# A change to a kernel

A Trainium2 kernel in raw Bass. Each change is traced through the code before it is run; then its result is given, and at the end why.

## The inputs

From the reference program:

~~~python
kernel_name = 'mk_recurrent_d2_jaxref_r8_63f2a5'
~~~

The reference program's inputs, by name, type and shape:

~~~text
L0_attn_x: float32 [2, 1024, 512]
L0_attn_Wq: float32 [512, 16, 32]
L0_attn_bq: float32 [16, 32]
L0_attn_Wk: float32 [512, 16, 8]
L0_attn_bk: float32 [16, 8]
L0_attn_Wv: float32 [512, 16, 8]
L0_attn_bv: float32 [16, 8]
L0_ffn_gate_w: float32 [513, 3]
L0_ffn_gate_b: float32 [3]
L0_ffn_w1: float32 [3, 512, 512]
L0_ffn_b1: float32 [3, 512]
L0_ffn_w2: float32 [3, 512, 512]
L0_ffn_b2: float32 [3, 512]
L1_attn_Wq: float32 [512, 512]
L1_attn_Wk: float32 [128, 512]
L1_attn_Wv: float32 [128, 512]
L1_attn_Wo: float32 [512, 512]
L1_ffn_qweight_gu: uint32 [64, 2752]
L1_ffn_qzeros_gu: uint32 [4, 344]
L1_ffn_scales_gu: float32 [4, 2752]
L1_ffn_g_idx_gu: int32 [512]
L1_ffn_qweight_down: uint32 [172, 512]
L1_ffn_qzeros_down: uint32 [10, 64]
L1_ffn_scales_down: float32 [10, 512]
L1_ffn_g_idx_down: int32 [1376]
~~~

## The kernel

This version passes the check below. Parts that the changes do not touch are left out, as marked.

~~~python
from contextlib import ExitStack
import concourse.bass as bass
from concourse import mybir
F32 = mybir.dt.float32
F32R = mybir.dt.float32r
U32 = mybir.dt.uint32
I32 = mybir.dt.int32
ALU = mybir.AluOpType
ACT = mybir.ActivationFunctionType
AX = mybir.AxisListType
P = 128
B, T, E = 2, 1024, 512
TOKENS = B * T
TILES = TOKENS // P
# ... lines 15 to 17 left out
KT = E // P
D, H, HKV = 16, 32, 8
G = H // HKV
EXPERTS = 3
EPS = 1e-5
QKV = 3 * D * HKV + EXPERTS + 1
NB = D * HKV
# ... lines 25 to 31 left out
def layer0(nc, x, Wq, bq, Wk, bk, Wv, bv, gate_w, gate_b, w1, b1, w2, b2, ident_d, strength_d, x1_d):
    with ExitStack() as ctx:
        def sb(name, shape, dt=F32):
            return ctx.enter_context(nc.sbuf_tensor(name, shape, dt))
        def sem(name):
            return ctx.enter_context(nc.semaphore(name))
        SL, UB, WB, AB = 2, 3, 3, 3
        NF = SL * KT
        BT = TILES // B
        QB = 3 * NB
        BR = 32 + EXPERTS
        w1h, w1l = sb("w1h", [P, SL, KT, E], F32R), sb("w1l", [P, SL, KT, E], F32R)
        w2h, w2l = sb("w2h", [P, SL, KT, E], F32R), sb("w2l", [P, SL, KT, E], F32R)
        wst = sb("wst", [P, WB, KT, E])
        w3h, w3l = sb("w3h", [P, KT, QKV], F32R), sb("w3l", [P, KT, QKV], F32R)
        b2r = sb("b2r", [BR, E], F32R)
        b2on = sb("b2on", [BR, B, SL, P], F32R)
        b1_sb, b1m = sb("b1_sb", [P, EXPERTS, KT]), sb("b1m", [P, B, SL, 2, KT])
        ident, ones = sb("ident", [P, P]), sb("ones", [P, P])
        mean_var, stats = sb("mean_var", [P, TILES, 2]), sb("stats", [P, TILES, 6])
        nmean, rstd, nmr = sb("nmean", [P, TILES]), sb("rstd", [P, TILES]), sb("nmr", [P, TILES])
        neg_half, veps = sb("neg_half", [P, TILES]), sb("veps", [P, TILES])
        abs_sum, strength, weighed = sb("abs_sum", [P, TILES]), sb("strength", [P, 2, TILES]), sb("weighed", [P, 2, TILES])
        bias_row = sb("bias_row", [P, B, QKV])
        lrow = sb("lrow", [1, B, 3 * EXPERTS])
        means, ratio = sb("means", [P, 2]), sb("ratio", [P, 1])
        logits0, ge, rank = sb("logits0", [P, EXPERTS]), sb("ge", [P, EXPERTS]), sb("rank", [P, EXPERTS])
        sel = sb("sel", [P, 2, EXPERTS])
        msk, oh = sb("msk", [P, B, SL, 2]), sb("oh", [P, B, SL, EXPERTS])
        idx = sb("idx", [1, B, SL], I32)
        prods, sel_slot = sb("prods", [P, 2, SL, EXPERTS]), sb("sel_slot", [P, B, 2, SL])
        em, emo, msel = sb("em", [BR, EXPERTS]), sb("emo", [BR, SL, EXPERTS]), sb("msel", [BR, SL])
        xb = sb("xb", [P, UB, TPC, E])
        xn = sb("xn", [P, 2, E])
        xth, xtl = sb("xth", [P, KT, CH], F32R), sb("xtl", [P, KT, CH], F32R)
        t0 = sb("t0", [P, 2, CH])
        ah, al = sb("ah", [P, AB, CH], F32R), sb("al", [P, AB, CH], F32R)
        qkv = sb("qkv", [P, TPC, QKV])
        moe = sb("moe", [P, TPC, E])
        pa, pb = sb("pa", [P, D, D, HKV]), sb("pb", [P, D, HKV, D])
        sc, at = sb("sc", [P, D, D]), sb("at", [P, D, D])
        so = sb("so", [P, D, HKV])
        s_sb = sb("s_sb", [P, TPC, D, HKV])
        gl, gexp = sb("gl", [P, TPC, EXPERTS]), sb("gexp", [P, TPC, EXPERTS])
        gt = sb("gt", [P, 6, TPC])
        coef, coef2 = sb("coef", [P, TPC, SL]), sb("coef2", [P, TPC, SL])
        bank = ctx.enter_context(nc.psum_tensor("bank", [P, 8, 512], F32))
        smax = bank[:, 1, 0:D]
        rsum = bank[:, 1, D:3 * D].rearrange("p (u d) -> p u d", u=2)
        b2f = t0[0:BR, 0]
        qst, w3f = wst[:, WB - 1], flat(wst[:, 1])[:, 0:KT * QKV].rearrange("p (k q) -> p k q", k=KT)
        pa_row = pa[:, :, :, :].rearrange("p a b c -> p (a b c)")
        gwr, junk = pa_row[0:1, 0:E * EXPERTS], pa_row[0:1, E * EXPERTS:(E + 1) * EXPERTS + E - EXPERTS]
# ... lines 85 to 90 stand in the diff
        xout = [sem(f"xout{u}") for u in range(UB)]
        w_in = [sem(f"w_in{u}") for u in range(WB)]
        qkv_in, ident_in, row_in, small_in = sem("qkv_in"), sem("ident_in"), sem("row_in"), sem("small_in")
        consts, mean_done, rstd_done, abs_done = sem("consts"), sem("mean_done"), sem("rstd_done"), sem("abs_done")
        q_summed, w3_hi, w3_lo = sem("q_summed"), sem("w3_hi"), sem("w3_lo")
        row_ready, row_ps, x0_ready, lrow_ready, lrow_ps = (sem(n) for n in ("row_ready", "row_ps", "x0_ready", "lrow_ready", "lrow_ps"))
        weighed_done, ratio_ps, routed, masked = (sem(n) for n in ("weighed_done", "ratio_ps", "routed", "masked"))
        hi_done, w1_ready, w2_ready = sem("hi_done"), sem("w1_ready"), sem("w2_ready")
        xn_ready, tp_ready, xth_ready, xtl_ready = sem("xn_ready"), sem("tp_ready"), sem("xth_ready"), sem("xtl_ready")
        qkv_ps, qkv_ready = sem("qkv_ps"), sem("qkv_ready")
        p1_done, redA, sc_ready, exp_done, p2_done, redB = (sem(n) for n in ("p1_done", "redA", "sc_ready", "exp_done", "p2_done", "redB"))
        gl_ready, gexp_ready, coef_ready = sem("gl_ready"), sem("gexp_ready"), sem("coef_ready")
        f1_ps, act_ready, sum_ready, split_ready = (sem(n) for n in ("f1_ps", "act_ready", "sum_ready", "split_ready"))
        f2_step, moe_first, moe_ready = sem("f2_step"), sem("moe_first"), sem("moe_ready")
        gate_ready, x1_ready = sem("gate_ready"), sem("x1_ready")
        x1v = x1_d.rearrange("(c t p) e -> p c t e", p=P, t=TPC)
        xv = x.rearrange("b (c t p) e -> p (b c) t e", p=P, t=TPC)
        def piece(c):
            return (xb[:, 0], xb[:, 1], xb[:, 2], moe[:, :, :])[c]
        def piece_in(c):
            return (xin[0], xin[1], xin[2], x3_in)[c]
        def turn_bank(t):
            return bank[:, (0, 2, 0, 3)[t]]
        def project_bank(t):
            return bank[:, (0, 2, 3, 0)[t]]
        def router_bank(b):
            return bank[:, (5, 0)[b]]
        block = ctx.enter_context(nc.Block())
        @block.sync
        def _(sp):
            for c in range(2):
                sp.dma_start(xb[:, c], xv[:, c]).then_inc(xin[c], 16)
            sp.dma_start(qst, Wq.rearrange("(k p) d h -> p k (d h)", p=P)).then_inc(qkv_in, 16)
            sp.dma_start(w3f[:, :, NB:2 * NB], Wk.rearrange("(k p) d h -> p k (d h)", p=P)).then_inc(qkv_in, 16)
            sp.dma_start(w3f[:, :, 2 * NB:3 * NB], Wv.rearrange("(k p) d h -> p k (d h)", p=P)).then_inc(qkv_in, 16)
# ... lines 126 to 131 stand in the diff
            sp.wait_ge(routed, 1)
            first = [sp.value_load(idx[0:1, 0, s:s + 1], min_val=0, max_val=EXPERTS - 1) for s in range(SL)]
            weights(0, first[0])
            sp.wait_ge(w3_lo, 1)
            weights(1, first[0])
            weights(2, first[1])
            sp.wait_ge(w1_ready, 1)
            weights(3, first[1])
            sp.wait_ge(routed, 2)
            second = [sp.value_load(idx[0:1, 1, s:s + 1], min_val=0, max_val=EXPERTS - 1) for s in range(SL)]
            sp.wait_ge(w2_ready, 1)
            weights(4, second[0])
            sp.wait_ge(w1_ready, 2)
            weights(5, second[0])
            sp.wait_ge(w2_ready, 2)
            weights(6, second[1])
            for c in range(CHUNKS):
                u = c % UB
                sp.wait_ge(x1_ready, (c + 1) * TPC)
                sp.dma_start(x1v[:, c], xb[:, u]).then_inc(xout[u], 16)
                if c == 0:
                    sp.wait_ge(xout[0], 16)
                    sp.dma_start(xb[:, 0], xv[:, UB]).then_inc(xin[0], 16)
                    sp.wait_ge(w1_ready, 3)
                    weights(7, second[1])
            sp.wait_ge(xout[0], 32)
            sp.wait_ge(xout[1], 16)
            sp.wait_ge(xout[2], 16)
        @block.gpsimd
        def _(pool):
            pool.memset(ones[:, :], 1.0)
            pool.memset(neg_half[:, :], -0.5)
            pool.memset(w3f[:, :, QKV - 1:QKV], 0.0)
            pool.memset(bias_row[:, :, QKV - 1:QKV], 0.0)
            pool.memset(oh[:, :, :, :], 0.0)
            pool.drain().then_inc(consts, 1)
            def scales(c):
                tiles = slice(c * TPC, c * TPC + TPC)
                pool.wait_ge(mean_done, c + 1)
                pool.tensor_scalar(veps[:, tiles], mean_var[:, tiles, 1], EPS, None, ALU.add)
                pool.drain()
                pool.tensor_tensor(rstd[:, tiles], veps[:, tiles], neg_half[:, tiles], ALU.pow)
                pool.drain()
                pool.tensor_tensor(nmr[:, tiles], nmean[:, tiles], rstd[:, tiles], ALU.mult).then_inc(rstd_done, 1)
            def low_part_w2(n):
                pool.wait_ge(hi_done, n + 1)
                s = n % 4 // 2
                pool.tensor_tensor(w2l[:, s], wst[:, n % WB], w2h[:, s].bitcast(F32), ALU.subtract).then_inc(w2_ready, 1)
            def scores(c, t):
                i = c * TPC + t
                pool.wait_ge(qkv_ready, i + 1)
                if i > 0:
                    pool.wait_ge(redA, i)
                q = qkv[:, t, 0:NB].rearrange("p (d o h) -> p d o h", o=1, h=HKV).broadcast_to([P, D, D, HKV])
                k = qkv[:, t, NB:2 * NB].rearrange("p (o e h) -> p o e h", o=1, h=HKV).broadcast_to([P, D, D, HKV])
                pool.tensor_tensor(pa[:, :, :, :], q, k, ALU.mult).then_inc(p1_done, 1)
            def mix(c, t):
                i = c * TPC + t
                pool.wait_ge(exp_done, i + 1)
# ... lines 191 to 202 stand in the diff
            scores(0, 0)
            low_part_w2(1)
            scales(3)
            pool.wait_ge(abs_done, 3 * TPC)
            for c in range(CHUNKS):
                if c > 0:
                    scores(c, 0)
                for t in range(TPC):
                    if t + 1 < TPC:
                        scores(c, t + 1)
                    mix(c, t)
                    if t == 0 and c % 2 == 0:
                        low_part_w2(4 * (c // 2) + 3)
                if c == 1:
                    low_part_w2(5)
        @block.scalar
        def _(act):
            act.dma_start(ident[:, :], ident_d).then_inc(ident_in, 16)
            act.dma_start(gwr, gate_w[0:E].rearrange("(o a) e -> o (a e)", o=1)).then_inc(row_in, 16)
            act.dma_start(bqr, bq.rearrange("(o d) h -> o (d h)", o=1)).then_inc(row_in, 16)
            act.dma_start(brow[:, NB:2 * NB], bk.rearrange("(o d) h -> o (d h)", o=1)).then_inc(row_in, 16)
            act.dma_start(brow[:, 2 * NB:3 * NB], bv.rearrange("(o d) h -> o (d h)", o=1)).then_inc(row_in, 16)
            for b in range(B):
                act.dma_start(lrow[:, b, EXPERTS:2 * EXPERTS], gate_w[E:E + 1]).then_inc(row_in, 16)
                act.dma_start(lrow[:, b, 2 * EXPERTS:], gate_b.rearrange("(o e) -> o e", o=1)).then_inc(row_in, 16)
            act.dma_start(strength[:, :, :], strength_d).then_inc(small_in, 16)
            act.wait_ge(consts, 1)
            act.activation(weighed[:, 0, 0:1], neg_half[:, 0:1], ACT.Abs)
            def magnitudes(c):
                act.wait_ge(piece_in(c), 16)
                act.wait_ge(mean_done, c + 1)
                for t in range(TPC):
                    k = c * TPC + t
                    if c < 2 and t % 2 == 0:
                        act.drain()
                    to = (bank[:, 6 + t % 2], bank[:, 6 + t % 2], magnitude[:, t], moe[:, t])[c]
                    act.activation(to, piece(c)[:, t], ACT.Abs, bias=nmean[:, k:k + 1],
                                   accum_out=abs_sum[:, k:k + 1]).then_inc(abs_done, 1)
            def first_token(b):
                k = b * BT
                act.wait_ge(rstd_done, 2 * b + 1)
                if b > 0:
                    act.wait_ge(lrow_ready, b)
                act.activation(x0n, piece(2 * b)[0:1, 0], ACT.Identity, bias=nmr[0:1, k:k + 1],
                               scale=rstd[0:1, k:k + 1]).then_inc(x0_ready, 1)
            def normalize(c, t):
                k = c * TPC + t
                if t == 0:
                    act.wait_ge(xin[c % UB], 16 * (c // UB + 1))
                    act.wait_ge(rstd_done, c + 1)
                if k >= 2:
                    act.wait_ge(tp_ready, k - 1)
                act.activation(xn[:, t % 2], xb[:, c % UB, t], ACT.Identity, bias=nmr[:, k:k + 1],
                               scale=rstd[:, k:k + 1]).then_inc(xn_ready, 1)
            def high_part_x(c, t):
                if c > 0 and t == 0:
                    act.wait_ge(f1_ps, c * NF)
                act.wait_ge(tp_ready, c * TPC + t + 1)
                act.activation(xth[:, :, t * P:t * P + P], turn_bank(t).rearrange("p (k q) -> p k q", k=KT),
                               ACT.Copy).then_inc(xth_ready, 1)
            def high_part_w(n):
                s = n % 4 // 2
                act.wait_ge(w_in[n % WB], 16 * (n // WB + 1))
                if n >= 4:
                    last = NF + s * KT + KT
                    act.wait_ge((f1_ps, f2_step)[n % 2], last)
                act.activation((w1h, w2h)[n % 2][:, s], wst[:, n % WB], ACT.Copy).then_inc(hi_done, 1)
            def functions(c, m):
                g, b, s, n = c * NF + m, c // 2, m // KT, m % KT
                act.wait_ge(f1_ps, g + 1)
                if g >= 2:
                    act.wait_ge(sum_ready, g - 1)
                for i, f in enumerate((ACT.Tanh, (ACT.Silu, ACT.Gelu)[s])):
                    to = (t0[:, m % 2], bank[:, 2 + m % 2])[i]
                    mm = act.activation(to, bank[:, 2 + m % 2], f, bias=b1m[:, b, s, i, n:n + 1], scale=msk[:, b, s, i:i + 1])
                mm.then_inc(act_ready, 1)
            def gate_silu(c, t):
                act.wait_ge(moe_ready, c * TPC + t + 1)
                if c + 1 < CHUNKS:
                    act.wait_ge(qkv_ready, (c + 2) * TPC)
                if t >= 1:
                    act.wait_ge(x1_ready, c * TPC + t)
                act.activation(bank[:, 0], moe[:, t], ACT.Silu).then_inc(gate_ready, 1)
            def exponentials(c, t):
                i = c * TPC + t
                act.wait_ge(sc_ready, i + 1)
                if i > 0:
                    act.wait_ge(p2_done, i)
                act.activation(at[:, :, :], sc[:, :, :], ACT.Exp, scale=D ** -0.5).then_inc(exp_done, 1)
            def first_slot(c):
                act.wait_ge(f2_step, c * NF + KT)
                act.wait_ge(coef_ready, c + 1)
                for t in range(TPC):
                    act.activation(moe[:, t], bank[:, 4 + t], ACT.Copy, scale=coef[:, t, 0:1]).then_inc(moe_first, 1)
            magnitudes(0)
            first_token(0)
            magnitudes(1)
            normalize(0, 0)
# ... lines 301 to 316 stand in the diff
            magnitudes(2)
            for c in range(CHUNKS):
                for m in range(NF):
                    if m == 0:
                        act.wait_ge(masked, 2 + c // 2)
                    functions(c, m)
                    if m == 5:
                        first_slot(c)
                    if c == 0 and m in (0, 1):
                        high_part_w(2 + m)
                    if c == 0 and m == 2:
                        magnitudes(3)
                    if c == 1 and m in (4, 6):
                        high_part_w(4 + (m - 4) // 2)
                    if c == 2 and m in (0, 1):
                        high_part_w(6 + m)
                    if c > 0 and m < TPC:
                        gate_silu(c - 1, m)
                    if m == 1:
                        act.wait_ge(gl_ready, c + 1)
                        act.activation(gexp[:, :, :], gl[:, :, :], ACT.Exp).then_inc(gexp_ready, 1)
                        exponentials(c, 0)
                    if m in (2, 4, 6):
                        exponentials(c, m // 2)
                    if c + 1 < CHUNKS and m in (5, 6):
                        normalize(c + 1, m - 5)
                if c + 1 < CHUNKS:
                    high_part_x(c + 1, 0)
                    normalize(c + 1, 2)
                    high_part_x(c + 1, 1)
                    normalize(c + 1, 3)
                    high_part_x(c + 1, 2)
                    high_part_x(c + 1, 3)
            for t in range(TPC):
                gate_silu(CHUNKS - 1, t)
        @block.vector
        def _(dve):
            def statistics(c):
                tiles = range(c * TPC, c * TPC + TPC)
                dve.wait_ge(piece_in(c), 16)
                for t in tiles:
                    dve.bn_stats(stats[:, t], piece(c)[:, t - c * TPC])
# ... lines 359 to 364 left out
            def low_part_x(c, t):
                dve.wait_ge(xth_ready, c * TPC + t + 1)
                dve.tensor_tensor(xtl[:, :, t * P:t * P + P], turn_bank(t).rearrange("p (k q) -> p k q", k=KT),
                                  xth[:, :, t * P:t * P + P].bitcast(F32), ALU.subtract).then_inc(xtl_ready, 1)
            def low_part_w1(n):
                dve.wait_ge(hi_done, n + 1)
                s = n % 4 // 2
                dve.tensor_tensor(w1l[:, s], wst[:, n % WB], w1h[:, s].bitcast(F32), ALU.subtract).then_inc(w1_ready, 1)
            def token_logits(b):
                gview = gwr.rearrange("p (a e) -> p e a", e=EXPERTS)
                dve.wait_ge(x0_ready, b + 1)
                for e in range(EXPERTS):
# ... lines 377 to 379 left out
            def weigh(b):
# ... lines 381 to 385 left out
                for k in range(2):
                    dve.tensor_tensor(weighed[:, k, tiles], strength[:, k, tiles], abs_sum[:, tiles], ALU.mult)
                dve.drain().then_inc(weighed_done, 1)
            def route(b):
# ... lines 390 to 392 left out
                dve.tensor_copy(logits0[:, :], at_bank[:, 2 * BT:2 * BT + EXPERTS])
                dve.tensor_copy(ge[:, :], at_bank[:, 2 * BT + 2 * EXPERTS:2 * BT + 3 * EXPERTS])
# ... lines 395 to 402 left out
                gates = bias_row[:, b, QB:QB + EXPERTS]
                dve.scalar_tensor_tensor(out=gates, in0=at_bank[:, 2 * BT + EXPERTS:2 * BT + 2 * EXPERTS],
# ... lines 405 to 412 left out
                dve.tensor_tensor(rank[:, 1:2], ge[:, 0:1], ge[:, 2:3], ALU.subtract)
# ... lines 414 to 424 left out
            def masks(b):
# ... lines 426 to 432 left out
                for s, e in enumerate((2, 1)):
                    dve.tensor_scalar(b1m[:, b, s, 0], b1_sb[:, 0], msk[:, b, s, 0:1], None, ALU.mult)
                    dve.tensor_scalar(b1m[:, b, s, 1], b1_sb[:, e], msk[:, b, s, 1:2], None, ALU.mult)
                dve.drain()
                for i in range(2):
                    dve.tensor_tensor(prods[:, i], oh[:, b], sel[:, i:i + 1].broadcast_to([P, SL, EXPERTS]), ALU.mult)
                dve.tensor_tensor(emo[:, :, :], oh[0:BR, b], em[:, :].rearrange("p (o e) -> p o e", o=1).broadcast_to([BR, SL, EXPERTS]),
# ... lines 440 to 444 left out
                for s in range(SL):
                    dve.tensor_scalar(b2on[:, b, s], ones[0:BR, :], msel[:, s:s + 1], None, ALU.mult)
                dve.drain().then_inc(masked, 1)
            def projected(c, t):
                i = c * TPC + t
                dve.wait_ge(qkv_ps, i + 1)
                dve.tensor_tensor(qkv[:, t], project_bank(t)[:, 0:QKV], bias_row[:, c // 2], ALU.add).then_inc(qkv_ready, 1)
            def scores(c, t):
# ... lines 453 to 457 left out
                dve.tensor_tensor(sc[:, :, :], sc[:, :, :], smax.rearrange("p (d o) -> p d o", o=1).broadcast_to([P, D, D]),
                                  ALU.subtract).then_inc(sc_ready, 1)
# ... lines 460 to 464 left out
            def mix(c, t):
# ... lines 466 to 468 left out
                dve.tensor_tensor(s_sb[:, t], so[:, :, :], rsum[:, t % 2].rearrange("p (d o) -> p d o", o=1).broadcast_to([P, D, HKV]),
                                  ALU.mult)
            def gate_shift(c):
                lg = qkv[:, :, QB:QB + EXPERTS]
                dve.tensor_reduce(gt[:, 0], lg, AX.X, ALU.max)
                dve.drain()
                dve.tensor_tensor(gl[:, :, :], lg, gt[:, 0].rearrange("p (t o) -> p t o", o=1).broadcast_to([P, TPC, EXPERTS]),
                                  ALU.subtract).then_inc(gl_ready, 1)
            def gate(c):
# ... lines 478 to 480 left out
                dve.tensor_tensor(gt[:, 1], gexp[:, :, 0], gexp[:, :, 1], ALU.max)
                dve.tensor_tensor(gt[:, 2], gexp[:, :, 0], gexp[:, :, 1], ALU.min)
                dve.drain()
                dve.tensor_tensor(gt[:, 3], gt[:, 1], gexp[:, :, 2], ALU.min)
                dve.tensor_tensor(gt[:, 4], gt[:, 1], gexp[:, :, 2], ALU.max)
                dve.drain()
                dve.tensor_tensor(gt[:, 5], gt[:, 3], gt[:, 2], ALU.max)
                dve.scalar_tensor_tensor(out=gt[:, 0], in0=gt[:, 0], scalar=1e-8, in1=gt[:, 4], op0=ALU.mult, op1=ALU.add)
                dve.drain()
                dve.tensor_tensor(gt[:, 0], gt[:, 0], gt[:, 5], ALU.add)
                dve.drain()
                dve.reciprocal(gt[:, 1], gt[:, 0])
                dve.drain()
                dve.tensor_tensor(gt[:, 4], gt[:, 4], gt[:, 1], ALU.mult)
                dve.tensor_tensor(gt[:, 5], gt[:, 5], gt[:, 1], ALU.mult)
                dve.drain()
                for i, dst in enumerate((coef, coef2)):
                    val = gt[:, 4 + i].rearrange("p (t o) -> p t o", o=1).broadcast_to([P, TPC, SL])
                    dve.tensor_tensor(dst[:, :, :], val, sel_slot[:, b, i:i + 1].broadcast_to([P, TPC, SL]), ALU.mult)
                dve.drain()
                dve.tensor_tensor(coef[:, :, :], coef[:, :, :], coef2[:, :, :], ALU.add).then_inc(coef_ready, 1)
            def sum_functions(c, m):
                dve.wait_ge(act_ready, c * NF + m + 1)
                dve.tensor_tensor(bank[:, 2 + m % 2], bank[:, 2 + m % 2], t0[:, m % 2], ALU.add).then_inc(sum_ready, 1)
            def low_part_a(c, m):
                g = c * NF + m
                if g >= AB:
                    dve.wait_ge(f2_step, g - AB + 1)
                dve.drain()
                dve.tensor_copy(ah[:, g % AB], bank[:, 2 + m % 2])
                dve.drain()
                dve.tensor_tensor(al[:, g % AB], bank[:, 2 + m % 2], ah[:, g % AB].bitcast(F32), ALU.subtract).then_inc(split_ready, 1)
            def second_slot(c):
                dve.wait_ge(moe_first, (c + 1) * TPC)
                dve.wait_ge(f2_step, (c + 1) * NF)
                for t in range(TPC):
                    dve.scalar_tensor_tensor(out=moe[:, t], in0=bank[:, 4 + t], scalar=coef[:, t, 1:2],
                                             in1=moe[:, t], op0=ALU.mult, op1=ALU.add).then_inc(moe_ready, 1)
            def finish(c, t):
                dve.wait_ge(gate_ready, c * TPC + t + 1)
                m4 = bank[:, 0].rearrange("p (a g) -> p a g", g=G)
                s4 = s_sb[:, t].rearrange("p d (h o) -> p (d h) o", o=1).broadcast_to([P, NB, G])
                dve.tensor_tensor(m4, m4, s4, ALU.mult)
                dve.drain()
                dve.tensor_tensor(xb[:, c % UB, t], bank[:, 0], xb[:, c % UB, t], ALU.add).then_inc(x1_ready, 1)
            def second_biases():
                dve.wait_ge(small_in, 64)
                dve.tensor_tensor(em[:, :], ident[0:BR, 0:EXPERTS], ident[0:BR, 32:BR], ALU.add)
                dve.tensor_copy(b2r[:, :], b2f)
                dve.drain()
                dve.tensor_tensor(b2r[32:BR], b2f[32:BR], b2r[32:BR].bitcast(F32), ALU.subtract)
            dve.memset(b2f, 0.0)
            dve.drain().then_inc(masked, 1)
            statistics(0)
            statistics(1)
            dve.wait_ge(row_in, 16 * (4 + 2 * B))
            token_logits(0)
            dve.wait_ge(consts, 1)
            dve.wait_ge(qkv_in, 64)
            dve.tensor_reduce(w3f[:, :, 0:NB], qst.rearrange("p k (d g) -> p k d g", g=G), AX.X, ALU.add).then_inc(q_summed, 1)
            dve.wait_ge(small_in, 16)
            weigh(0)
            low_part_x(0, 0)
            low_part_x(0, 1)
            route(0)
            low_part_x(0, 2)
            low_part_x(0, 3)
            dve.tensor_reduce(brow[:, 0:NB], bqr.rearrange("p (d g) -> p d g", g=G), AX.X, ALU.add)
            dve.drain().then_inc(row_ready, 1)
            second_biases()
# ... lines 551 to 557 stand in the diff
            projected(0, 1)
            low_part_w1(0)
            token_logits(1)
            projected(0, 2)
            projected(0, 3)
            for c in range(CHUNKS):
                if c > 0:
                    for t in range(3):
                        projected(c, t)
                if c > 0:
                    scores(c, 0)
                    projected(c, 3)
                dve.drain()
                for m in range(NF):
                    sum_functions(c, m)
                    low_part_a(c, m)
                    if m == NF - 1 and c + 1 < CHUNKS:
                        low_part_x(c + 1, 0)
                        low_part_x(c + 1, 1)
                    if m == 0:
                        gate_shift(c)
                    if c > 0 and m < TPC:
                        finish(c - 1, m)
                    if m == 1:
                        sums(c, 0)
                    if m in (1, 3, 5):
                        scores(c, (m + 1) // 2)
                    if m in (2, 4, 6):
                        mix(c, m // 2 - 1)
                        sums(c, m // 2)
                    if m == 3:
                        gate(c)
                    if c == 0 and m == 0:
                        statistics(3)
                        scores(0, 0)
                    if c == 0 and m == 1:
                        low_part_w1(2)
                    if c == 0 and m == 4:
                        weigh(1)
                    if c == 0 and m == 6:
                        route(1)
                        masks(1)
# ... lines 600 to 611 left out
        def _(pe):
# ... lines 613 to 622 left out
            def project(c):
                for t in range(TPC):
# ... lines 625 to 629 left out
                    for k in range(KT):
                        mm = three(pe, project_bank(t)[:, 0:QKV], xth[:, k, t * P:t * P + P], xtl[:, k, t * P:t * P + P],
                                   w3h[:, k], w3l[:, k], k == 0, k == KT - 1)
                    mm.then_inc(qkv_ps, 1)
            def router(b):
                pe.wait_ge(lrow_ready, b + 1)
                pe.matmul(router_bank(b)[:, 2 * BT:2 * BT + 3 * EXPERTS], ones[0:1, :], lrow[0:1, b], start=True, stop=True).then_inc(lrow_ps, 1)
# ... lines 637 to 667 left out
            pe.wait_ge(ident_in, 16)
# ... lines 669 to 675 left out
            pe.matmul(bank[:, 4, 0:QB], ones[0:1, :], brow, start=True, stop=True).then_inc(row_ps, 1)
            pe.wait_ge(w3_lo, 1)
            project(0)
            pe.wait_ge(masked, 2)
# ... lines 680 to 705 left out
QKT = 2 * NB + E
NG = B * HKV
NBITS, PACK = 4, 8
def layer1_projections(nc, Wq, Wk, Wv, ident_d, rotate_d, cos_d, sin_d, x1_d, q_scr, k_scr, xth, xtl, v_all,
                       qz_gu, sc_gu, gi_gu, qz_d, sc_d, gi_d, shift_d, lane_shift_d, row_d, s_gu_scr, z_gu_scr, gi_scr,
                       hot_gu, hot_d, sd, zd, lane_shift, lent):
    with ExitStack() as ctx:
        def sb(name, shape, dt=F32):
            return ctx.enter_context(nc.sbuf_tensor("c_" + name, shape, dt))
        def sem(name):
            return ctx.enter_context(nc.semaphore("c_" + name))
# ... lines 717 to 737 left out
        bank = ctx.enter_context(nc.psum_tensor("c_bank", [P, 8, 512], F32))
        w_in, ident_in, table_in = sem("w_in"), sem("ident_in"), sem("table_in")
# ... lines 740 to 760 left out
        def _(sp):
# ... lines 762 to 772 left out
            sp.dma_start(idb, gi_scr.rearrange("(o k) -> o k", o=1).broadcast_to([2 * SD, E + INTER])).then_inc(idb_in, 16)
# ... lines 774 to 779 left out
            def store(c, u, b):
                for m in range(ROT):
                    sp.wait_ge(ql_ready, c * ROT + m + 1)
                    heads = P // D
                    if m < ROT - 1:
                        dst, parts = q_scr[bass.ds(b * (HKV * G) + m * heads, heads)], (qh, ql, qh)
                    else:
                        dst, parts = k_scr[bass.ds(b * HKV, HKV)], (qh, qh, ql)
# ... lines 788 to 803 left out
        def _(pool):
            pool.sem_inc(qc_ready, 2)
            pool.memset(v_all[:, :, :, D:], 0.0)
            pool.memset(neg_half[:, :], -0.5)
            pool.drain()
            pool.memset(v_all[:, :, :, D:D + 1], 1.0)
# ... lines 810 to 833 left out
        def _(act):
            act.dma_start(ident[:, :], ident_d).then_inc(ident_in, 16)
            act.dma_start(rotate[:, :], rotate_d).then_inc(ident_in, 16)
# ... lines 837 to 851 left out
            for o in range(OT):
                act.wait_ge(w_tp, o + 1)
                act.activation(wth[:, :, o * P:o * P + P], bank[:, o % 2].rearrange("p (k q) -> p k q", k=KT),
                               ACT.Copy).then_inc(w_hi, 1)
# ... lines 856 to 863 left out
            def high_parts(now, tiles):
                c = now[0]
                for t in tiles:
                    act.wait_ge(tp_ready, c * TPC + t + 2)
                    act.activation(xth[:, :, bass.ds((c * TPC + t) * P, P)], bank[:, t % 2].rearrange("p (k q) -> p k q", k=KT),
                                   ACT.Copy).then_inc(xth_ready, 1)
# ... lines 870 to 872 left out
            def body(now, after):
                c, u, b = now
                for m in range(OT):
# ... lines 876 to 881 left out
                    act.activation(qf[:, m % 2], bank[:, 2 + m % 2], ACT.Copy).then_inc(qf_ready, 1)
                    if m >= 1:
# ... lines 884 to 886 left out
                        act.activation(qh[:, k % 2], qs[:, k % 2], ACT.Copy).then_inc(qh_ready, 1)
# ... lines 888 to 893 left out
        def _(dve):
            dve.sem_inc(rope_ready, 2)
            dve.sem_inc(v_ready, 1)
            for o in range(OT):
                dve.wait_ge(w_hi, o + 1)
                dve.tensor_tensor(wtl[:, :, o * P:o * P + P], bank[:, o % 2].rearrange("p (k q) -> p k q", k=KT),
                                  wth[:, :, o * P:o * P + P].bitcast(F32), ALU.subtract).then_inc(w_lo, 1)
# ... lines 901 to 910 left out
            def small_arrays():
# ... lines 912 to 916 left out
                for packed, out, rows in ((zg, zu, ZR), (zdp, zdu, SD)):
                    n = packed.shape[1]
                    dve.tensor_tensor(out[:, :, :], packed[:, :].rearrange("p (c o) -> p c o", o=1).broadcast_to([rows, n, PACK]),
                                      shift[0:rows, :].rearrange("p (o i) -> p o i", o=1).broadcast_to([rows, n, PACK]),
                                      ALU.logical_shift_right)
                dve.drain()
                dve.tensor_tensor(sgl[:, :], sg[:, :], sgh[:, :].bitcast(F32), ALU.subtract)
                dve.tensor_tensor(sdl[:, :], sdn, sd[0:SD].bitcast(F32), ALU.subtract)
# ... lines 925 to 938 left out
            def low_parts(now, tiles):
                c = now[0]
                for t in tiles:
                    dve.wait_ge(xth_ready, c * TPC + t + 1)
                    at = bass.ds((c * TPC + t) * P, P)
                    dve.tensor_tensor(xtl[:, :, at], bank[:, t % 2].rearrange("p (k q) -> p k q", k=KT),
                                      xth[:, :, at].bitcast(F32), ALU.subtract).then_inc(xtl_ready, 1)
# ... lines 946 to 950 left out
            def body(now, after):
                c, u, b = now
                for m in range(ROT):
# ... lines 954 to 959 left out
                    dve.tensor_tensor(ql[:, m % 2], qs[:, m % 2], qh[:, m % 2].bitcast(F32), ALU.subtract).then_inc(ql_ready, 1)
# ... lines 961 to 965 left out
                for t in range(TPC):
                    last = dve.tensor_copy(v_all[:, bass.ds(b * HKV, HKV), u * TPC + t, 0:D],
                                           bank[:, 6, t * P:t * P + P].rearrange("p (g d) -> p g d", d=D))
# ... lines 969 to 974 left out
        def _(pe):
# ... lines 976 to 979 left out
            pe.wait_ge(ident_in, 32)
# ... lines 981 to 1021 left out
def layer1_ffn(nc, qw_gu, qw_d, hot_gu, hot_d, sd, zd, lane_shift, s_gu_scr, z_gu_scr, xth, xtl, acc):
    with ExitStack() as ctx:
        def sb(name, shape, dt=F32):
            return ctx.enter_context(nc.sbuf_tensor("d_" + name, shape, dt))
        def sem(name):
            return ctx.enter_context(nc.semaphore("d_" + name))
# ... lines 1028 to 1037 left out
        bank = ctx.enter_context(nc.psum_tensor("d_bank", [P, 8, 512], F32))
# ... lines 1039 to 1057 left out
        def _(sp):
            def body(s, b):
# ... lines 1060 to 1063 left out
                for n, kind in PIECES:
# ... lines 1065 to 1067 left out
                    if kind == "gu":
                        src = qgv[bass.ds((b * 2 + n) * (P // PACK), P // PACK), :, f0:f0 + w]
                        for h in range(2):
                            sp.dma_start(dst[:, h * W:h * W + w],
                                         src[:, h].rearrange("r (o f) -> r o f", o=1).broadcast_to([P // PACK, PACK, w])).then_inc(qw_in[n], 16)
                    else:
# ... lines 1074 to 1076 left out
                        sp.dma_start(dst[0:rows * PACK, :],
                                     src.rearrange("r (o f) -> r o f", o=1).broadcast_to([rows, PACK, E])).then_inc(qw_in2, 16)
# ... lines 1079 to 1094 left out
        def _(dve):
# ... lines 1096 to 1106 left out
            def piece(s, b, n, kind):
# ... lines 1108 to 1126 left out
                dve.tensor_tensor(v3(wf[:, :]), v3(wq[:, :]), v3(bank[:, first + 1]), ALU.subtract)
# ... lines 1128 to 1132 left out
                dve.tensor_tensor(into[1], v3(wf[:, :]), into[0].bitcast(F32), ALU.subtract).then_inc(w_ready, 1)
            def product(s, b, u, n):
# ... lines 1135 to 1138 left out
                dve.tensor_tensor(hl[0:rows, v], hs[0:rows, v], hh[0:rows, v].bitcast(F32), ALU.subtract).then_inc(hl_ready, 1)
# ... lines 1140 to 1173 left out
        def _(act):
            def body(s, b):
                if s == -1:
                    return
                for u in range(2):
                    for n in range(len(STEPS[s])):
# ... lines 1180 to 1188 left out
                        act.activation(hh[0:rows, v], hs[0:rows, v], ACT.Copy).then_inc(hh_ready, 1)
# ... lines 1190 to 1267 left out
QB = T // P
HALF = T // CH
QPH = CH // P
PART = 3 * D
# ... lines 1272 to 1276 left out
ITEMS = [(h, q, at, min(CH, (q + 1) * P - at)) for h in range(HG) for q in range(QB) for at in range(0, (q + 1) * P, CH)]
# ... lines 1278 to 1302 left out
def layer1_attention(nc, ident_d, mask_d, fixed_d, q_scr, k_scr, v_all, ctx_sb):
    with ExitStack() as ctx:
        def sb(name, shape, dt=F32):
            return ctx.enter_context(nc.sbuf_tensor("f_" + name, shape, dt))
        def sem(name):
            return ctx.enter_context(nc.semaphore("f_" + name))
# ... lines 1309 to 1312 left out
        vst = sb("vst", [P, STACKS, QB, 2 * D])
        prob = sb("prob", [P, 2, HG, CH])
        mx = sb("mx", [P, STACKS, 2, 2, QB])
        mx_first = sb("mx_first", [P, 2, 2, QB])
        mt = sb("mt", [HG * QB, STACKS, P], F32R)
        ctxt = sb("ctxt", [P, HALF, CH])
        rden = sb("rden", [P, QPH, HG])
        bank = ctx.enter_context(nc.psum_tensor("f_bank", [P, 8, 512], F32))
# ... lines 1321 to 1329 left out
        st_ps, exp_done, masked, av_done, vst_ready = (sem(n) for n in ("st_ps", "exp_done", "masked", "av_done", "vst_ready"))
# ... lines 1331 to 1364 left out
        def _(sp):
# ... lines 1366 to 1372 left out
            def maxima(g, first=False):
                n, u, _ = g
                sp.wait_ge(spare_free, (NI if first else use_of(n - 1, "turn maxima")) + 1 + SPARE)
                for par in range(2):
                    sp.dma_start(qst[M_ROW + par:M_ROW + par + 1, u].rearrange("o i (b q) -> o (i b) q", q=P).bitcast(F32),
                                 mt[par * 2 * QB:(par + 1) * 2 * QB, u].bitcast(F32)).then_inc(m_in[u], 16)
# ... lines 1379 to 1391 left out
        def _(pool):
# ... lines 1393 to 1396 left out
            def step(c, g, todo, before, after, second):
                n = g[0]
                h, k = UNITS[c // 2]
                if diagonal(h, k):
# ... lines 1401 to 1403 left out
                    pool.affine_select(out=p, in_=p, compare_op=ALU.is_ge, fill=0.0, base=0,
                                       pattern=[[0, 2], [1, P]], channel_multiplier=-1).then_inc(masked, 1)
# ... lines 1406 to 1411 left out
        def _(act):
# ... lines 1413 to 1416 left out
            def turn(n, h):
                act.wait_ge(av_done, n * NU + (QPH if h == 0 else NU) + 2)
                act.wait_ge(spare_ps, (use_of(n - 1, "turn half") if h == 0 else use_of(n, "turn the group before")) + 1)
                act.activation(ctxt[:, h], sum_bank, ACT.Copy).then_inc(ctxt_ready, 1)
            def step(c, g, todo, before, after, second):
# ... lines 1422 to 1430 left out
                act.activation(prob[:, c // 2 % 2, c % 2 * 2:c % 2 * 2 + 2, lo:], score_bank[c % 2][:, :, lo:], ACT.Exp,
                               scale=D ** -0.5).then_inc(exp_done, 1)
            groups(act, step, lambda g, number: turn(g[0], 1))
        @block.vector
        def _(dve):
            dve.wait_ge(fixed_in, 16)
            for u in range(STACKS):
                dve.tensor_copy(kst[:, u], fixed[:, :, :].broadcast_to([P, 2, T])).then_inc(cleared, 1)
# ... lines 1439 to 1456 left out
            def maxima(g, number, v):
                u = g[1]
                dve.wait_ge(spare_ps, number + 1)
                dve.tensor_copy(mt[:, u], spare[v][0:HG * QB, 0:P]).then_inc(spare_free, 1)
            def normalize(g, h, number, v):
# ... lines 1462 to 1464 left out
                turned = spare[v].rearrange("p (b h d) -> p b h d", h=HG, d=2 * D)
                dve.reciprocal(rden[:, :, :], turned[:, :, :, D])
                dve.drain()
                dve.tensor_tensor(ctx_sb[:, bass.ds(n, 1), h * QPH:(h + 1) * QPH].rearrange("p n b (h d) -> p (n b) h d", d=D),
                                  turned[:, :, :, 0:D], rden[:, :, :].rearrange("p b (h o) -> p b h o", o=1).broadcast_to([P, QPH, HG, D]),
# ... lines 1470 to 1489 left out
        def _(pe):
# ... lines 1491 to 1499 left out
            def maxima(g, number, v):
# ... lines 1501 to 1503 left out
                pe.transpose(spare[v][0:HG * QB, 0:P], mx[:, u].rearrange("p a b c -> p (a b c)"), ident[:, :]).then_inc(spare_ps, 1)
# ... lines 1505 to 1515 left out
            def weighed(g, i):
# ... lines 1517 to 1520 left out
                if diagonal(h, k):
                    pe.wait_ge(masked, n * DIAG + 2 * sum(diagonal(*unit) for unit in UNITS[:i + 1]))
# ... lines 1523 to 1527 left out
                for hh in range(HG):
                    mm = pe.matmul(sum_bank[2 * D * hh:2 * D * (hh + 1), lo:], vst[:, u, k], prob[:, i % 2, hh, lo:],
# ... lines 1530 to 1569 left out
def layer1_output(nc, Wo, ident_d, x1_d, ctx_sb, acc, out):
    with ExitStack() as ctx:
        def sb(name, shape, dt=F32):
            return ctx.enter_context(nc.sbuf_tensor("g_" + name, shape, dt))
        def sem(name):
            return ctx.enter_context(nc.semaphore("g_" + name))
# ... lines 1576 to 1582 left out
        bank = ctx.enter_context(nc.psum_tensor("g_bank", [P, 8, 512], F32))
# ... lines 1584 to 1618 left out
        def _(pool):
            pool.sem_inc(ct_tp, 2)
            with pool.Fori(0, B) as b:
                for qb in range(QB):
                    pool.wait_ge(ct_tp, b * QB + qb + 1)
                    pool.tensor_copy(ct[:, qb % 2].rearrange("p (g d) -> p g d", g=HKV),
                                     ctx_sb[:, bass.ds(b * HKV, HKV), qb]).then_inc(ct_ready, 1)
        @block.scalar
        def _(act):
            for o in range(KT):
                act.wait_ge(w_tp, o + 1)
                act.activation(woh[:, :, o * P:o * P + P], k4(bank[:, o % 2]), ACT.Copy).then_inc(w_hi, 1)
            def body(t, u, j):
                act.wait_ge(ct_tp, t + 3)
                act.wait_ge(proj_ps, t + 1)
                act.activation(cth[:, u], k4(bank[:, u]), ACT.Copy).then_inc(cth_ready, 1)
# ... lines 1635 to 1638 left out
        def _(dve):
            for o in range(KT):
                dve.wait_ge(w_hi, o + 1)
                dve.tensor_tensor(wol[:, :, o * P:o * P + P], k4(bank[:, o % 2]), woh[:, :, o * P:o * P + P].bitcast(F32),
                                  ALU.subtract).then_inc(w_lo, 1)
            dve.sem_inc(ctl_ready, 2)
            dve.wait_ge(x_in, 16)
            def low_part(t, u):
                dve.wait_ge(cth_ready, t + 1)
                dve.tensor_tensor(ctl[:, u], k4(bank[:, u]), cth[:, u].bitcast(F32), ALU.subtract).then_inc(ctl_ready, 1)
# ... lines 1649 to 1685 left out
def program(nc, i, out, x1=None):
    x1_d = nc.dram_tensor("x1_d", [TOKENS, E], F32).ap() if x1 is None else x1
    if x1 is None:
        layer0(nc, i["L0_attn_x"], i["L0_attn_Wq"], i["L0_attn_bq"], i["L0_attn_Wk"], i["L0_attn_bk"], i["L0_attn_Wv"],
               i["L0_attn_bv"], i["L0_ffn_gate_w"], i["L0_ffn_gate_b"], i["L0_ffn_w1"], i["L0_ffn_b1"], i["L0_ffn_w2"],
               i["L0_ffn_b2"], i["ident_d"], i["strength_d"], x1_d)
    q_scr = nc.dram_tensor("q_scr", [B * HKV * G, 3, D, T], F32).ap()
    k_scr = nc.dram_tensor("k_scr", [B * HKV, 3, D, T], F32).ap()
# ... lines 1694 to 1696 left out
    with nc.sbuf_tensor("acc", [P, TILES, E], F32) as acc, nc.sbuf_tensor("v_all", [P, NG, T // P, 2 * D], F32) as v_all:
# ... lines 1698 to 1711 left out
        with nc.sbuf_tensor("ctx_sb", [P, NG, T // P, HG * D], F32) as ctx_sb:
            layer1_attention(nc, i["ident_d"], i["mask_d"], i["fixed_d"], q_scr, k_scr, v_all, ctx_sb)
            layer1_output(nc, i["L1_attn_Wo"], i["ident_d"], x1_d, ctx_sb, acc, out)
def shape_constants():
    import numpy as np
    f = np.float32
    heads_per_tile = P // D
# ... lines 1719 to 1721 left out
    c["strength_d"] = np.stack([text / f((T - VISION) * E), ~text / f(VISION * E)], 1).astype(f)
    inv = (f(1.0) / (f(500000.0) ** (np.arange(0, D, 2, dtype=f) / f(D)))).astype(f)
# ... lines 1724 to 1733 left out
    for m in range(P):
        first = m % D < D // 2
        rotate[m + D // 2 if first else m - D // 2, m] = -1 if first else 1
# ... lines 1737 to 1758 left out
~~~

## The check

Each version is built for the chip and then run in the instruction-level simulator with its race detector on. The run must end, and the outputs must be finite and agree with the reference within bounds. A version can fail by a data race, a semaphore race, a deadlock, NaN or inf, wrong values, a read of memory that it has not written, or a refusal by the build. The simulator fills memory that was never written with NaN and refuses most reads of bytes that still belong to an earlier tile.

## Change 1, to the kernel above

~~~diff
--- before.py
+++ after.py
@@ -85,6 +85,7 @@
         magnitude = pb[:, :, :, :].rearrange("p a b c -> p (a b c)").rearrange("p (t e) -> p t e", t=TPC)
         qkv_row = flat(qkv[:, :, :])
         brow, bqr = qkv_row[0:1, 0:QB], qkv_row[0:1, QB:QB + E]
+        v_turned = w3f[:, :, 2 * NB:QB].rearrange("p k (d h) -> p k h d", h=HKV)
         x0n = s_sb[:, :, :, :].rearrange("p a b c -> p (a b c)")[0:1, :]
         xin = [sem(f"xin{u}") for u in range(UB)]
         x3_in = sem("x3_in")
@@ -126,6 +127,10 @@
             sp.dma_start(w3f[:, :, QB:QB + EXPERTS], gate_w[0:E].rearrange("(k p) e -> p k e", p=P)).then_inc(qkv_in, 16)
             sp.dma_start(xb[:, 2], xv[:, 2]).then_inc(xin[2], 16)
             sp.dma_start(moe[:, :, :], xv[:, 3]).then_inc(x3_in, 16)
+            sp.dma_start(b1_sb[:, :, :], b1.rearrange("e (k p) -> p e k", p=P), allow_slow_non_contiguous=True).then_inc(small_in, 16)
+            sp.wait_ge(masked, 1)
+            sp.dma_start(b2f[0:EXPERTS], b2).then_inc(small_in, 16)
+            sp.dma_start(b2f[32:BR], b2).then_inc(small_in, 16)
             def weights(n, which):
                 w = (w1, w2)[n % 2]
                 sp.dma_start(wst[:, n % WB], w[bass.ds(which, 1)].rearrange("e (k p) f -> p (e k) f", p=P)).then_inc(w_in[n % WB], 16)
@@ -191,12 +196,16 @@
                 if i > 0:
                     pool.wait_ge(redB, i)
                 a = at[:, :, :].rearrange("p d (o e) -> p d o e", o=1).broadcast_to([P, D, HKV, D])
-                v = qkv[:, t, 2 * NB:3 * NB].rearrange("p (o e h) -> p o h e", o=1, h=HKV).broadcast_to([P, D, HKV, D])
+                v = qkv[:, t, 2 * NB:3 * NB].rearrange("p (o h e) -> p o h e", o=1, h=HKV).broadcast_to([P, D, HKV, D])
                 pool.tensor_tensor(pb[:, :, :, :], a, v, ALU.mult).then_inc(p2_done, 1)
             scales(0)
             scales(1)
             pool.wait_ge(w3_hi, 1)
-            pool.tensor_tensor(w3l[:, :, :], w3f, w3h[:, :, :].bitcast(F32), ALU.subtract).then_inc(w3_lo, 1)
+            pool.tensor_tensor(w3l[:, :, 0:2 * NB], w3f[:, :, 0:2 * NB], w3h[:, :, 0:2 * NB].bitcast(F32), ALU.subtract)
+            pool.tensor_tensor(w3l[:, :, 2 * NB:QB].rearrange("p k (h d) -> p k h d", h=HKV), v_turned,
+                               w3h[:, :, 2 * NB:QB].bitcast(F32).rearrange("p k (h d) -> p k h d", h=HKV), ALU.subtract)
+            pool.tensor_tensor(w3l[:, :, QB:], w3f[:, :, QB:], w3h[:, :, QB:].bitcast(F32), ALU.subtract)
+            pool.drain().then_inc(w3_lo, 1)
             scales(2)
             pool.wait_ge(lrow_ready, B)
             pool.wait_ge(w1_ready, 1)
@@ -301,16 +310,15 @@
             normalize(0, 1)
             high_part_x(0, 0)
             act.wait_ge(q_summed, 1)
-            act.activation(w3h[:, :, :], w3f, ACT.Copy).then_inc(w3_hi, 1)
+            act.activation(w3h[:, :, 0:2 * NB], w3f[:, :, 0:2 * NB], ACT.Copy)
+            act.activation(w3h[:, :, 2 * NB:QB].rearrange("p k (h d) -> p k h d", h=HKV), v_turned, ACT.Copy)
+            act.activation(w3h[:, :, QB:], w3f[:, :, QB:], ACT.Copy)
+            act.drain().then_inc(w3_hi, 1)
             normalize(0, 2)
             high_part_x(0, 1)
             normalize(0, 3)
             high_part_x(0, 2)
             high_part_x(0, 3)
-            act.dma_start(b1_sb[:, :, :], b1.rearrange("e (k p) -> p e k", p=P), allow_slow_non_contiguous=True).then_inc(small_in, 16)
-            act.wait_ge(masked, 1)
-            act.dma_start(b2f[0:EXPERTS], b2).then_inc(small_in, 16)
-            act.dma_start(b2f[32:BR], b2).then_inc(small_in, 16)
             first_token(1)
             high_part_w(0)
             high_part_w(1)
@@ -551,7 +559,9 @@
             masks(0)
             dve.wait_ge(row_ps, 1)
             for b in range(B):
-                dve.tensor_copy(bias_row[:, b, 0:QB], bank[:, 4, 0:QB])
+                dve.tensor_copy(bias_row[:, b, 0:2 * NB], bank[:, 4, 0:2 * NB])
+                dve.tensor_copy(bias_row[:, b, 2 * NB:QB].rearrange("p (h d) -> p h d", h=HKV),
+                                bank[:, 4, 2 * NB:QB].rearrange("p (d h) -> p h d", h=HKV))
             dve.drain()
             statistics(2)
             projected(0, 0)
~~~

### Trace

1. Hunks in the diff's order.
 - `v_turned`: a view of `w3f[:, :, 2 * NB:QB]` with d and h swapped.
 - SP: gains the `b1_sb` load (+16 `small_in`), `wait_ge(masked, 1)` and two `b2f` loads (+16 `small_in` each), placed before the `routed` wait.
 - Pool: `mix` reads `v` as (h e) instead of (e h), and the `w3l` subtraction becomes three ops plus a drain carrying `w3_lo`.
 - ScalarE: the `w3h` copy becomes three ops plus a drain carrying `w3_hi`, and the four lines of `small_in` loads are removed.
 - VectorE: the `bias_row` copy out of bank 4 becomes two copies, the second turned.

2. Numbers for the view. D=16, H=32, HKV=8, NB=128, QB=384, QKV=388, KT=4. `v_turned` is [128, 4, 8, 16] with steps 388, 1, 8. The name is built after `w3f`, and its bytes are filled by the Wv load counted in `qkv_in`. That operand has one partition dim and three free dims with element steps, in SBUF. It is a legal form for ScalarE and Pool.

3. Is `w3h` fully written by the three pieces? The ranges are 0:256, 256:384 and 384:388, so every column is covered once. Column 387 of `w3f` comes from the Pool memset before `consts`. ScalarE waits `q_summed`, which VectorE raises after `dve.wait_ge(consts, 1)` and `dve.wait_ge(qkv_in, 64)`, so both sources are complete. `act.drain().then_inc(w3_hi, 1)` follows all three copies; the Trainium skill says a drain waits for the engine to go fully idle, so the increment stands for all three. Closed.

4. Does `w3l` match? Pool reads `v_turned` and the turned range of `w3h`, both shaped [128, 4, 8, 16], after `w3_hi`. The three outputs are disjoint and none reads another's output, so nothing is needed between them. The drain carries `w3_lo` to 1, which PE (`project(0)`) and SP (before `weights(1, ...)`, which overwrites `wst[:, 1]`, where `w3f` lives) wait for. Closed by the drain.

5. Do the layouts agree? V weight column 256 + h·16 + d now holds Wv[d, h]. The bias copy reads bank 4 as (d h) through "p (d h) -> p h d" and writes "(h d)", giving the same index. `mix` reads (h e) with e = d. For h=1, e=0 the column is 272 in all three. K stays at (e h) in `scores`, with columns 128:256 unturned. One PSUM input and an SBUF output is legal for `tensor_copy`. Gate columns 384:387 are written elsewhere, in `route`, and were not in the old copy either. Closed.

6. Does the new SP wait block anything? `masked` becomes 1 from `dve.memset(b2f, 0.0)` and `dve.drain().then_inc(masked, 1)`, VectorE's first instructions, which wait on nothing. SP then goes on to `routed`. All SP loads that others need at the start are issued before the wait. No cycle here. The `b2f` loads also follow the memset, so rows 3 to 31 stay zero and there is no overwrite. `t0` is next written by `functions(0, 0)`, after `wait_ge(masked, 2)`. In VectorE's program, `masks(0)`, which brings `masked` to 2, comes after `second_biases()`. Closed.

7. Who increments `small_in` and who waits on it? The increments are strength (ScalarE queue, +16), `b1_sb` (+16) and two `b2f` loads (+16 each), total 64. The printed waits are VectorE `dve.wait_ge(small_in, 16)` before `weigh(0)`, and `dve.wait_ge(small_in, 64)` in `second_biases`. The 64 is the full total, so it stays sound. Question: can the 16 be met by something other than strength?

8. Before the change. ScalarE issued `b1_sb` after `high_part_x(0, 3)`. That call waits `tp_ready` 4. `turn_bank` is (0, 2, 0, 3), so the third transpose reuses bank 0, which `low_part_x(0, 0)` reads; VectorE runs that after the 16 wait and `weigh(0)`. The PE wait that protects bank 0 is in left-out lines, but on such a reuse the b1 load came only once VectorE had passed the 16. Only strength could fill 0 to 16.

9. After the change. SP issues `b1_sb` right behind the `moe` load. SP's program holds no wait at all before it: the first SP wait is `masked` 1, which comes after it. Strength is issued by ScalarE behind `ident`, the `row_in` loads and so on. Nothing orders SP against ScalarE here, and both loads are in flight on `small_in` at once. Is there any line making strength land first? `consts`, `row_in` 128 and `qkv_in` 64 precede the wait on VectorE, but none counts strength: the `row_in` loads are issued earlier on the same queue, and the Trainium skill says completion is not FIFO per issuing engine.

10. Counting by hand: b1 lands first gives `small_in` = 16 with strength still in flight, and VectorE passes. A mixed case also works, for the Trainium skill warns that two DMAs in flight on one semaphore can fill each other's count, each engine posting its own +1; 8 from strength and 8 from b1 make 16 with neither complete. After the `masked` wait, the `b2f` loads can also join before strength is done. The wait for 16 can therefore be met by different increments, and `weigh(0)` then reads `strength[:, k, tiles]` without an ordering on its writer.

11. Remaining place: is `b1_sb` read too early? `masks` reads it in VectorE program order after `second_biases` and the wait for 64. It stays covered.

12. Weighing. The turned V layout, the three-piece splits and the new SP wait close. The unclosed place is `dve.wait_ge(small_in, 16)`: it is ambiguous on every schedule, because the b1 load is ordered neither behind it nor behind strength. The unordered read of `strength` is its consequence. The forecast is a semaphore race on `small_in`.

Verdict before the run: it fails with a semaphore race (chance of passing: 4 in 100).

### Result

The version failed with a semaphore race.

~~~text
SemaphoreRace: DVE (I-739) waits for semaphore $113 small_in >= 16, which can be met by SP (I-60) (incremented it to 16) and also by SP (I-63) (incremented it to 64): on hardware the wait may pass after either.
~~~

## Trying a fix

Steps 9 and 10 found it: I-739 is likely `dve.wait_ge(small_in, 16)`, and SP's I-60 (to 16) and I-63 (to 64) are likely the `b1_sb` load and the last `b2f` load. The repair orders all three SP loads behind strength; one SP wait does so.

~~~diff
--- before.py
+++ after.py
@@ -128,4 +128,5 @@
             sp.dma_start(xb[:, 2], xv[:, 2]).then_inc(xin[2], 16)
             sp.dma_start(moe[:, :, :], xv[:, 3]).then_inc(x3_in, 16)
+            sp.wait_ge(small_in, 16)
             sp.dma_start(b1_sb[:, :, :], b1.rearrange("e (k p) -> p e k", p=P), allow_slow_non_contiguous=True).then_inc(small_in, 16)
             sp.wait_ge(masked, 1)
~~~

At the new wait only strength can have raised `small_in`, so 16 means strength has landed. The later 48 are ordered after the increments that VectorE's wait for 16 counts; its wait for 64 stays the full total. ScalarE issues strength before any wait, and the early SP loads precede the new one, so no cycle forms. The remaining risk is a second fault, hidden so far, in the turned V layout or the split copies. Chance of passing: 90 in 100.

The patched version passed the check.

The pass confirms the forecast: the added `sp.wait_ge(small_in, 16)` closes the race, and no second fault shows in the turned V layout or the split copies in the simulator; the patched version was not run on a chip. It cures the fault and keeps the whole change. The order behind strength is one repair and not the only one: a semaphore for the strength load alone would also leave a single way to meet VectorE's first wait. What it gives up is the overlap of the strength load with the `b1_sb` load, and SP's later loads also stand behind strength.

## Why change 1 failed

The deciding rule: an increment that a wait for a count leaves out is safe if it is ordered after that wait, or after the increments the wait counted. It races only when it is ordered after neither. The message shows the check applying this: in change 1 neither order holds for the three SP loads, and an SP increment is what took the count to 16. Before the change the `b1_sb` load was likely held behind VectorE's wait through PE's bank reuse, in left-out lines. On a chip `weigh(0)` could read `strength` before it lands (not run), so harm is possible and depends on timing.

The trace in hindsight. The forecast was right, and steps 9 and 10 decided it. Step 8 rested on left-out PE waits for its account of the earlier protection, and the result does not confirm that account. The turned V layout and the split `w3h` and `w3l` operations, closed in steps 2 to 5, and the SP wait on `masked`, closed in step 6, are settled for the simulator by the patched version, which keeps all of them. In it the read of `strength` from step 10 is ordered behind its load.

To carry over. When a load that shares a semaphore is moved or added, list every increment of that semaphore. For each wait below the full total, check that every increment it does not mean to count is ordered after the wait, or after the increments that it counts. Here the wait for 16 out of 64 lost that order when the three loads left ScalarE's program.
